# A change to a kernel

A Trainium2 kernel in raw Bass for eight cores. Each change is traced through the code before it is run; then its result is given, and at the end why.

## The inputs

From the reference program:

~~~python
kernel_name = 'mk_sandwich_d1_jaxref_1024_8fa582'
~~~

The reference program's inputs, by name, type and shape, before any split over the cores:

~~~text
L0_attn_x: float32 [8, 4096, 1024]
L0_ffn_slot_init: float32 [64, 1024]
L0_ffn_w1: float32 [2048, 512]
L0_ffn_b1: float32 [512]
L0_ffn_w2: float32 [512, 64]
L0_ffn_b2: float32 [64]
L0_ffn_tau: float32 [1]
L0_ffn_Wih: float32 [3072, 1024]
L0_ffn_Whh: float32 [3072, 1024]
L0_ffn_bih: float32 [3072]
L0_ffn_bhh: float32 [3072]
L0_ffn_wq: float32 [1024, 256]
L0_ffn_bq: float32 [256]
L0_ffn_wk: float32 [1024, 256]
L0_ffn_bk: float32 [256]
L0_ffn_wv: float32 [1024, 1024]
L0_ffn_bv: float32 [1024]
L0_ffn_ln_g: float32 [1024]
L0_ffn_ln_b: float32 [1024]
L0_ffn_wvp: float32 [1024, 1024]
L0_ffn_bvp: float32 [1024]
L0_ffn_wo: float32 [1024, 1024]
L0_ffn_bo: float32 [1024]
~~~

## The kernel

This version passes the check below. Parts that the changes do not touch are left out, as marked.

~~~python
import numpy as np
import ml_dtypes
import concourse.bass as bass
import concourse.mybir as mybir
from concourse.bass_utils import run_bass_kernel_spmd
from contextlib import ExitStack
F32 = mybir.dt.float32
BF16 = mybir.dt.bfloat16
AF = mybir.ActivationFunctionType
OP = mybir.AluOpType
AX = mybir.AxisListType.X
P = 128
NT = 32
NP = NT // 2
D = 1024
H = 512
NS = 64
DQ = 256
# ... lines 19 to 29 stand in the diff
        self.count = 0
        self.ops = []
        self.reached = {}
    def _need(self, need):
        out = []
        for tok in need:
            if tok is None:
                continue
            sem, val = tok
            if self.reached.get(id(sem), 0) < val:
                self.reached[id(sem)] = val
                out.append(tok)
        return out
    def put(self, fn, *need):
        w = self._need(need)
        self.count += 1
        self.ops.append((w, fn, self.sem, 1))
        return (self.sem, self.count)
    def quiet(self, fn, *need):
        self.ops.append((self._need(need), fn, None, 0))
    def dma(self, sem, fn, *need):
        self.ops.append((self._need(need), fn, sem, 16))
        return (sem, 16)
    def wait(self, *need):
        self.ops.append((self._need(need), None, None, 0))
    def play(self, eng):
        for waits, fn, sem, inc in self.ops:
            for s, v in waits:
                eng.wait_ge(s, v)
            if fn is None:
                continue
            ins = fn(eng)
            if sem is not None:
                ins.then_inc(sem, inc)
def _build():
    nc = bass.Bass("TRN2", target_bir_lowering=False)
    def din(name, shp, dt=F32):
        return nc.dram_tensor(name, shp, dt, kind="ExternalInput").ap()
    x_d = din("x", [NT * P, D])
    out_d = nc.dram_tensor("out", [NT * P, D], F32, kind="ExternalOutput").ap()
# ... lines 70 to 76 stand in the diff
    spk_d = din("slotP", [P, H])
    whh_d = din("whh", [3, P, 8 * D])
    wmid_d = din("wmid", [NCHUNK, P, D])
    bih_d = din("bih", [3 * D])
    bhh_d = din("bhh", [3 * D])
    bqk_d = din("bqk", [P, 4])
    bv_d = din("bv", [D])
    lng_d = din("ln_g", [D])
# ... lines 85 to 90 stand in the diff
    x_r = x_d.rearrange("(j p) c -> p j c", p=P)
    out_r = out_d.rearrange("(j p) c -> p j c", p=P)
    def row(ap, n, parts):
        return ap.rearrange("(o j) -> o j", o=1).broadcast_to((parts, n))
    es = ExitStack()
    with es:
        sbt = lambda name, shp, dt=F32: es.enter_context(nc.sbuf_tensor(name, shp, dt))
        nsem = [0]
        def sem(name):
            nsem[0] += 1
            return es.enter_context(nc.semaphore(f"{name}_{nsem[0]}"))
        PE, DV, AC, PO = (Lane(sem(n)) for n in ("pe", "dv", "ac", "po"))
        SP = Lane(None)
        sb_x = sbt("sb_x", [P, NT * D])
        cmat = sbt("cmat", [P, 4 * P], BF16)
        c_e2 = sbt("ce2", [P, NT])
        c_ps = sbt("cps", [P, P])
        alpha = sbt("alpha", [P, NT * NS], BF16)
        gh = sbt("gh", [P, 3 * H])
        sT = sbt("sT", [P, 8 * NS], BF16)
        w2 = sbt("w2_s", [P, 4 * NS], BF16)
        b2b = sbt("b2b", [P, NS])
        mv = sbt("mv", [P, NT * 2])
        nm = sbt("nm", [P, NT])
        r1 = sbt("r1", [P, NT])
        sq = sbt("sqs", [P, NT])
# ... lines 117 to 132 stand in the diff
        R0 = es.enter_context(nc.psum_tensor("R0", [P, D], F32))
        R1 = es.enter_context(nc.psum_tensor("R1", [P, D], F32))
        R2 = es.enter_context(nc.psum_tensor("R2", [P, D], F32))
        R3 = es.enter_context(nc.psum_tensor("R3", [P, D], F32))
        RR = [R0, R1, R2, R3]
        SI = R2[:, 0:H]
        XB = R2[:, H:D].bitcast(BF16)
        BA = R3[:, 0:H]
        BB = R3[:, H:D]
# ... lines 142 to 160 stand in the diff
            return x1b[:, (j % NX1) * D:(j % NX1 + 1) * D]
        def x3s(j):
            return x3b[:, (j % NX3) * D:(j % NX3 + 1) * D]
        xTv = xT[:].rearrange("p (c t k) -> p c t k", t=2, k=P)
        kc = SP.dma(sem("c"), lambda s: s.dma_start(out=cmat[:], in_=cmat_d))
        xin = {}
        def load_x(a, n, *need):
            k = SP.dma(sem("x"), lambda s: s.dma_start(
                out=sb_x[:, a * D:(a + n) * D].rearrange("p (j c) -> p j c", c=D),
                in_=x_r[:, a:a + n, :]), *need)
# ... lines 171 to 240 stand in the diff
            if j >= 2:
                for h in range(2):
                    PE.quiet(lambda e, h=h: e.matmul(R[:, h * H:(h + 1) * H], upr, x1s(j - 2)[:, h * H:(h + 1) * H],
                                                     start=False, stop=False, skip_group_check=True),
                             kx1[j - 2], kx2[j - 2], kq[j - 2])
            if j >= 1:
                for h in range(2):
                    PE.quiet(lambda e, h=h: e.matmul(R[:, h * H:(h + 1) * H], one, x1s(j - 1)[:, h * H:(h + 1) * H],
                                                     start=(j == 1), stop=False, skip_group_check=True),
                             kx1[j - 1], kc)
            PE.quiet(lambda e: e.matmul(R[:, 0:H], tri, x1s(j)[:, 0:H], start=(j == 0), stop=True,
                                        skip_group_check=True), kx1[j], kc)
            kC[j] = PE.put(lambda e: e.matmul(R[:, H:D], tri, x1s(j)[:, H:D], start=(j == 0), stop=True,
                                              skip_group_check=True))
        def sq_c(j):
            kq[j] = AC.put(lambda a: a.activation(junk[:], RR[j % 2][:], AF.Square, scale=1.0 / 32.0,
                                                  accum_out=sq[:, j:j + 1]), kC[j], tt.get("junk"))
            tt["junk"] = kq[j]
        def scale2(j):
            t = PO.put(lambda g: g.tensor_tensor(s2[:, j:j + 1], sq[:, j:j + 1], c_e2[:, j:j + 1], op=OP.add),
                       kq[j], ke2)
            ks2[j] = PO.put(lambda g: g.tensor_tensor(s2[:, j:j + 1], s2[:, j:j + 1], half[:, 0:1], op=OP.pow), t)
        def make_x2(j):
            kx2[j] = DV.put(lambda v: v.scalar_tensor_tensor(xs(j), RR[j % 2][:], s2[:, j:j + 1], xs(j),
                                                             op0=OP.mult, op1=OP.add), ks2[j], kx1[j])
        def sq_x(j):
            kv[j] = AC.put(lambda a: a.activation(junk[:], xs(j), AF.Square, bias=nm[:, j:j + 1],
                                                  accum_out=vr[:, j:j + 1]), kx2[j], tt.get("junk"))
            tt["junk"] = kv[j]
        def make_x3(j):
            t = PO.put(lambda g: g.tensor_scalar(r3[:, j:j + 1], vr[:, j:j + 1], 1.0 / D, EPS,
                                                 op0=OP.mult, op1=OP.add), kv[j])
            t = PO.put(lambda g: g.tensor_tensor(r3[:, j:j + 1], r3[:, j:j + 1], half[:, 0:1], op=OP.pow), t)
            kx3[j] = PO.put(lambda g: g.tensor_scalar(x3s(j), xs(j), nm[:, j:j + 1], r3[:, j:j + 1],
                                                      op0=OP.add, op1=OP.mult),
                            t, kx2[j], ksi.get(j - NX3), kT.get(j - NX3))
        def trans(j):
            for dc in range(8):
                fn = lambda e, dc=dc: e.transpose(XB[:, dc * P:(dc + 1) * P],
                                                  x3s(j)[:, dc * P:(dc + 1) * P], eye)
                if dc < 7:
                    PE.quiet(fn, kx3[j], kxT.get(j - 1))
                else:
                    kT[j] = PE.put(fn)
        def evac_t(j):
            kxT[j] = DV.put(lambda v: v.tensor_copy(xTv[:, :, j % 2, :],
# ... lines 287 to 308 stand in the diff
                    fn = lambda e, t2=t2, jc=jc: e.matmul(
                        BA[:, t2 * NS:(t2 + 1) * NS], htb[:, jc * 2 * P + t2 * P:jc * 2 * P + (t2 + 1) * P],
                        w2[:, jc * NS:(jc + 1) * NS], start=(t2 == 0 and jc == 0), stop=(jc == 3),
                        skip_group_check=True)
# ... lines 313 to 352 stand in the diff
                                               alpha[:, j * NS:(j + 1) * NS], start=(j == 0 and dc == 0),
                                               stop=(j == NT - 1), skip_group_check=True)
                if dc < 7:
                    PE.quiet(fn, kal[j], kx3[j])
                else:
                    ksi[j] = PE.put(fn)
        kgh = {}
        def gate_h(g, bank, *need):
            for dc in range(8):
# ... lines 362 to 368 stand in the diff
                    else:
                        PE.quiet(fn, kwh[g], kst, *need)
# ... lines 371 to 474 stand in the diff
        bvpt = sbm("bvpt", [P, H])
        gt = sbm("gt", [P, H])
        bt = sbm("bt", [P, H])
        bot = sbm("bot", [P, D])
        aT = sbm("aT", [P, NP * P], BF16)
        siT = sbm("siT", [P, H], BF16)
        snb = sbm("snb", [P, H], BF16)
        snT = sbm("snT", [P, 8 * NS], BF16)
# ... lines 483 to 489 stand in the diff
        bqk = sbm("bqk_s", [P, 4])
        ebd = sbm("ebd", [P, P], BF16)
        ebT = sbm("ebT", [P, P], BF16)
        sm = sbm("smx", [P, 16])
        st3 = sbm("st3", [P, 4])
        last_c = kC[NT - 1]
        last_h = khB[NP - 1]
        last_l = kL[NP - 1]
        last_si = ksi[NT - 1]
# ... lines 499 to 521 stand in the diff
                s = src[h * H:(h + 1) * H] if n == H else src
                ks.append(SP.dma(sem(name), lambda e, h=h, s=s: e.dma_start(
                    out=dst[h * NS:(h + 1) * NS, :], in_=row(s, n, NS)), *after_ab))
            return ks
        kspk = SP.dma(sem("spk"), lambda e: e.dma_start(out=spk[:], in_=spk_d), *after_ab)
        kbin = bias2("bin", bihn, bih_d[2 * D:3 * D])
        kbv = bias2("bv", bvt, bv_d)
        kbqk = SP.dma(sem("bqk"), lambda e: e.dma_start(out=bqk[:], in_=bqk_d), *after_ab)
        DN = R1[:, 0:NS]
        for j in range(NT):
            fn = lambda e, j=j: e.matmul(DN, one, alpha[:, j * NS:(j + 1) * NS], start=(j == 0), stop=(j == NT - 1))
            if j < NT - 1:
                PE.quiet(fn, kal[j], kx2[NT - 1])
            else:
                kdn = PE.put(fn, kal[j])
        t = DV.put(lambda v: v.tensor_scalar(dnr[:], DN, 1e-8, None, op0=OP.add), kdn, *after_ab)
        t = DV.put(lambda v: v.reciprocal(dnr[:], dnr[:]), t)
        ksiT = DV.put(lambda v: v.tensor_tensor(
            siT[:].rearrange("p (c s) -> p c s", s=NS), SI.rearrange("p (c s) -> p c s", s=NS),
# ... lines 541 to 554 stand in the diff
                    fn = lambda e, dc=dc, h=h: e.matmul(
                        bank[h * NS:(h + 1) * NS, :], lhs[:, dc * NS:(dc + 1) * NS],
                        wch(c0 + dc)[:, h * H:(h + 1) * H], start=(dc == 0), stop=(dc == 7),
                        skip_group_check=True)
# ... lines 559 to 565 stand in the diff
        feed(8)
        pr = gh[:, 0:H]
        pz = gh[:, H:D]
        hn = gh[:, D:D + H]
        t = DV.put(lambda v: v.tensor_tensor(pr, G_R, pr, op=OP.add), kr, kgh[0])
# ... lines 571 to 577 stand in the diff
        kaT = {}
        def alpha_t(q):
            PT = R0[:, H:D].bitcast(BF16)
            for k in range(4):
                fn = lambda e, k=k: e.transpose(PT[:, k * P:(k + 1) * P],
                                                alpha[:, (4 * q + k) * P:(4 * q + k + 1) * P], eye)
                if k < 3:
                    PE.quiet(fn, kal[8 * q + 7], kx2[NT - 2], kaT.get(q - 1))
                else:
                    t = PE.put(fn)
            kaT[q] = AC.put(lambda a: a.activation(aT[:, 4 * q * P:4 * (q + 1) * P], PT[:, 0:4 * P], AF.Identity),
# ... lines 589 to 591 left out
        kn = proj(G_N, siT, 16, ksiT, kx2[NT - 2])
# ... lines 593 to 597 left out
        ksn = DV.put(lambda v: v.scalar_tensor_tensor(snb[:], pr, 0.5, hn, op0=OP.mult, op1=OP.add), t, *after_ab)
        t = DV.put(lambda v: v.scalar_tensor_tensor(hn, pr, 0.5, hn, op0=OP.mult, op1=OP.add), ksn)
        kspb = DV.put(lambda v: v.tensor_tensor(pz, hn, bvt[:], op=OP.add), t, *kbv)
        def turn(dst, src, ksrc, dup=1):
# ... lines 602 to 611 left out
            return tt["xb"]
        tt["xb"] = kxT[NT - 1]
        ksnT = turn(snT, snb, ksn)
        QK = R0[:, 0:H]
        for m in range(4):
            for dc in range(8):
                c = 24 + dc // 2
                o = (dc % 2) * H + m * P
                fn = lambda e, m=m, dc=dc, c=c, o=o: e.matmul(
                    QK[:, m * NS:(m + 1) * NS], wch(c)[:, o:o + P], snT[:, dc * NS:(dc + 1) * NS],
                    start=(m == 0 and dc == 0), stop=(dc == 7), skip_group_check=True)
# ... lines 623 to 629 stand in the diff
            tq = DV.put(lambda v, k=kc2: v.tensor_scalar(
                qd[:, k * P:(k + 1) * P].rearrange("p (u s) -> p u s", s=NS),
                QK[:, k * NS:(k + 1) * NS].unsqueeze(1).broadcast_to((P, 2, NS)), bqk[:, k:k + 1], 1.0 / 16.0,
                op0=OP.add, op1=OP.mult), kqk, kbqk)
            tk = DV.put(lambda v, k=kc2: v.tensor_scalar(
                kTs[:, k * NS:(k + 1) * NS], QK[:, (2 + k) * NS:(3 + k) * NS], bqk[:, 2 + k:3 + k], None,
                op0=OP.add), kqk, kbqk)
# ... lines 637 to 646 left out
        for h in range(2):
            te = AC.put(lambda a, h=h: a.activation(
                ebd[h * NS:(h + 1) * NS, h * NS:(h + 1) * NS], SC[h * NS:(h + 1) * NS, :], AF.Exp,
                bias=sm[h * NS:(h + 1) * NS, 1:2], accum_out=sm[h * NS:(h + 1) * NS, 2:3]), t, kebd)
# ... lines 651 to 661 left out
        kbo = bias2("bo", bot, bo_d, D)
# ... lines 663 to 679 left out
        kynT = turn(siT, snb, kyn)
        ksv = proj(BA, siT, 36, kynT, kvb)
        feed(4)
        ksvb = DV.put(lambda v: v.tensor_tensor(vb[:], BA, bvpt[:], op=OP.add), ksv, *kbvp)
        ksvT = turn(svT, vb, ksvb, dup=2)
        S2 = R0
        for dc in range(8):
            for h in range(2):
                fn = lambda e, dc=dc, h=h: e.matmul(
                    S2[:, h * H:(h + 1) * H], svT[:, dc * P:(dc + 1) * P], wch(44 + dc)[:, h * H:(h + 1) * H],
                    start=(dc == 0), stop=(dc == 7))
# ... lines 691 to 701 stand in the diff
            if j < NT:
                R = RR[j % 4]
                r = (j % 2) * NS
                for h in range(2):
                    fn = lambda e, h=h, R=R, r=r, j=j: e.matmul(
                        R[:, h * H:(h + 1) * H], aT[r:r + NS, (j // 2) * P:(j // 2 + 1) * P],
                        svd[r:r + NS, h * H:(h + 1) * H], start=True, stop=True)
                    if h == 0:
                        PE.quiet(fn, ksvd, kaT[j // 8], kf.get(j - 4))
# ... lines 711 to 713 left out
                t = AC.put(lambda a, R=R, j=j: a.activation(junk2[:], R[:], AF.Square, scale=1.0 / 32.0,
                                                            accum_out=sq[:, j:j + 1]),
# ... lines 716 to 723 left out
                sout.append(SP.dma(sem("out"), lambda s, j=j: s.dma_start(out=out_r[:, j, :], in_=xs(j)), kf[j]))
        SP.wait(*sout)
# ... lines 726 to 728 left out
        def _(s):
            SP.play(s)
        @blk.gpsimd
        def _(g):
            PO.play(g)
        @blk.vector
        def _(v):
            DV.play(v)
        @blk.scalar
        def _(a):
            AC.play(a)
        @blk.tensor
        def _(e):
# ... lines 742 to 753 left out
def kernel(**inputs):
# ... lines 755 to 759 left out
    pm = lambda w: np.ascontiguousarray(w.reshape(-1, P, w.shape[1]).transpose(1, 0, 2).reshape(P, -1))
    wihT = f["Wih"].T
    whhT = f["Whh"].T
    wqk = np.concatenate([f["wq"], f["wk"]], axis=1)
    wmid = np.concatenate(
        [_chunks(np.ascontiguousarray(wihT[:, g * D:(g + 1) * D])) for g in range(3)]
        + [wqk.reshape(4, 2, P, H).transpose(0, 2, 1, 3).reshape(4, P, D)]
# ... lines 767 to 773 stand in the diff
        "wmid": np.ascontiguousarray(wmid),
        "bih": f["bih"], "bhh": f["bhh"],
        "bqk": np.ascontiguousarray(np.concatenate([f["bq"].reshape(2, P), f["bk"].reshape(2, P)]).T),
        "bv": f["bv"], "ln_g": f["ln_g"], "ln_b": f["ln_b"], "bvp": f["bvp"], "bo": f["bo"],
        "c_mat": cm, "c_e2": e2, "c_ps": ps,
    }
    in_maps = [dict(shared, x=np.ascontiguousarray(x[c])) for c in range(NCORES)]
    res = run_bass_kernel_spmd(nc, in_maps, core_ids=list(range(NCORES)))
    return np.stack([r["out"] for r in res.results], axis=0)
~~~

## The check

Each version is built for the chip and then run in the instruction-level simulator with its race detector on. The run must end, and the outputs must be finite and agree with the reference within bounds. A version can fail by a data race, a semaphore race, a deadlock, NaN or inf, wrong values, a read of memory that it has not written, or a refusal by the build. The simulator fills memory that was never written with NaN and refuses most reads of bytes that still belong to an earlier tile. The race detector takes semaphore waits and drains, with what follows from them, as order. Queue order serves between TensorE's matmuls and transposes, except in the row-tile case below; on another engine it does not order a compute instruction's write after an earlier compute instruction's read, whatever the distance. It also counts as data races, when nothing orders them, two engines on one PSUM bank and 32-partition quadrant, reads included; two matmuls from different row tiles of one tiling mode into one bank and quadrant; and two Pool instructions in which different Q7 cores both read or both write the same 16 partitions, the cores being counted from each operand's start partition. A wait on an engine's compute instruction covers its earlier compute instructions. Most reads of SBUF or PSUM bytes last written under another tensor's name are refused, padding included.

## Change 1, to the kernel above

~~~diff
--- before.py
+++ after.py
@@ -19,11 +19,21 @@
 EPS = 1e-5
 NCORES = 8
 NX1 = 5
-NX3 = 6
-NW = 12
-NSTG = 3
+NX3 = 10
+NW = 6
+NMID = 9
+NSL = NW + NMID
 NCHUNK = 52
-PRE = NW
+BY_TILE = ("stats", "make_x1", "cumsum", "sq_c", "scale2", "make_x2", "sq_x", "make_x3", "trans",
+           "evac_t", "slot_in")
+ORDER = [
+    ("sq_c", 1), ("scale2", 1), ("gelu_b", -2), ("make_x1", 2), ("evac_t", -2), ("hidden_a", -2),
+    ("trans", -1), ("sq_x", 0), ("gelu_a", -2), ("slot_in", -10), ("make_x2", 1), ("evac_t", -1),
+    ("sq_x", 1), ("make_x1", 3), ("make_x3", 0), ("cumsum", 2), ("slot_in", -9), ("logits", -2),
+    ("cumsum", 3), ("hidden_b", -1), ("sq_c", 2), ("stats", 6), ("top", -2), ("scale2", 2),
+    ("exps", -3), ("make_x3", 1), ("shift", -2), ("stats", 7), ("trans", 0), ("make_x2", 2),
+    ("weigh", -3),
+]
 class Lane:
     def __init__(self, sem):
         self.sem = sem
@@ -70,7 +80,7 @@
     w1a_d = din("w1a", [P, 8 * H])
     w1b_d = din("w1b", [P, 8 * H])
     w2_d = din("w2", [P, 4 * NS])
-    b1_d = din("b1", [P, 4])
+    b1_d = din("b1", [H])
     b2_d = din("b2", [NS])
     tau_d = din("tau", [1])
     st_d = din("slotT", [P, 8 * NS])
@@ -85,6 +95,7 @@
     lnb_d = din("ln_b", [D])
     bvp_d = din("bvp", [D])
     bo_d = din("bo", [D])
+    wbf_d = nc.dram_tensor("wbf", [NCHUNK, P, D], BF16, kind="Internal").ap()
     cmat_d = din("c_mat", [P, 4 * P], BF16)
     ce2_d = din("c_e2", [P, NT])
     cps_d = din("c_ps", [P, P])
@@ -117,16 +128,13 @@
         s2 = sbt("s2", [P, NT])
         vr = sbt("vr", [P, NT])
         r3 = sbt("r3", [P, NT])
-        half = sbt("half", [P, 2])
+        half = sbt("half", [P, 4])
         tmp = sbt("tmp", [P, 8])
-        m1 = sbt("m1", [P, 1])
         smT = sbt("smT", [P, 8], BF16)
         smf = sbt("smf", [P, 8])
-        cT = sbt("cT", [P, 4])
-        b1s = sbt("b1s", [P, 4])
+        crow = sbt("crow", [P, H], BF16)
         tau = sbt("tau_s", [P, 1])
-        it4 = sbt("it4", [P, 1])
-        nit4 = sbt("nit4", [P, 1])
+        itau = sbt("itau", [P, 1])
         bn6 = sbt("bn6", [P, 24])
         wsl = sbt("wsl", [P, NW * D], BF16)
         tri, upr, one, eye = (cmat[:, k * P:(k + 1) * P] for k in range(4))
@@ -142,19 +150,22 @@
         ea = ExitStack()
         sba = lambda name, shp, dt=F32: ea.enter_context(nc.sbuf_tensor(name, shp, dt))
         x1b = sba("x1b", [P, NX1 * D], BF16)
+        w1a = sba("w1a_s", [P, 8 * H], BF16)
         junk = sba("junk", [P, D], BF16)
-        w1a = sba("w1a_s", [P, 8 * H], BF16)
         xT = sba("xT", [P, 8 * 2 * P], BF16)
         htb = sba("htb", [P, 4 * 2 * P], BF16)
         x3b = sba("x3b_s", [P, NX3 * D], BF16)
-        Lb = sba("Lb", [P, 2 * NS])
-        tb = sba("tb", [P, 2 * NS])
-        ab = sba("ab", [P, 2 * NS])
-        m8 = sba("m8", [P, 16])
-        nb = sba("nb", [P, 2])
-        zb = sba("zb", [P, 2])
-        rz = sba("rz", [P, 2])
-        w1b = wsl[:, 8 * D:8 * D + 8 * H]
+        Lb = sba("Lb", [P, 2 * 4 * NS])
+        db = sba("db", [P, 4 * NS])
+        eb = sba("eb", [P, 4 * NS])
+        mk = sba("mk", [P, 4 * NS])
+        m8 = sba("m8", [P, 2 * 32])
+        zb = sba("zb", [P, 4])
+        rz = sba("rz", [P, 4])
+        w1b = x3b[:, 6 * D:6 * D + 8 * H]
+        b1r = Lb[0:NS, 0:H]
+        whhs = sb_x[:, 20 * D:32 * D].bitcast(BF16)
+        bihs = sb_x[:, 16 * D:17 * D]
         def xs(j):
             return sb_x[:, j * D:(j + 1) * D]
         def x1s(j):
@@ -171,70 +182,62 @@
             for j in range(a, a + n):
                 xin[j] = k
         load_x(0, 1)
+        load_x(1, 1)
         ke2 = SP.dma(sem("e2"), lambda s: s.dma_start(out=c_e2[:], in_=ce2_d))
-        load_x(1, 1)
-        kb1 = SP.dma(sem("b1"), lambda s: s.dma_start(out=b1s[:], in_=b1_d))
+        load_x(2, 2)
         ktau = SP.dma(sem("tau"), lambda s: s.dma_start(out=tau[:], in_=row(tau_d, 1, P)))
+        kb1 = SP.dma(sem("b1"), lambda s: s.dma_start(out=b1r, in_=row(b1_d, H, NS)))
         kb2 = SP.dma(sem("b2"), lambda s: s.dma_start(out=b2b[:], in_=row(b2_d, NS, P)))
-        load_x(2, 2)
-        load_x(4, 4)
-        load_x(8, 4)
+        for a in range(4, 16, 4):
+            load_x(a, 4)
         kps = SP.dma(sem("ps"), lambda s: s.dma_start(out=c_ps[:], in_=cps_d))
-        kbh = []
+        kbh, kbi = [], []
         for g in range(3):
             for h in range(2):
-                kbh.append(SP.dma(sem("bh"), lambda s, g=g, h=h: s.dma_start(
+                kbh.append(AC.dma(sem("bh"), lambda a, g=g, h=h: a.dma_start(
                     out=gh[h * NS:(h + 1) * NS, g * H:(g + 1) * H],
                     in_=row(bhh_d[g * D + h * H:g * D + (h + 1) * H], H, NS))))
-        kbi = []
         for g in range(2):
             for h in range(2):
-                kbi.append(SP.dma(sem("bi"), lambda s, g=g, h=h: s.dma_start(
-                    out=sb_x[h * NS:(h + 1) * NS, 31 * D + g * H:31 * D + (g + 1) * H],
+                kbi.append(AC.dma(sem("bi"), lambda a, g=g, h=h: a.dma_start(
+                    out=bihs[h * NS:(h + 1) * NS, g * H:(g + 1) * H],
                     in_=row(bih_d[g * D + h * H:g * D + (h + 1) * H], H, NS))))
-        for a in range(12, 28, 4):
-            load_x(a, 4)
         def gdma(name, out, in_, *need):
             return PO.dma(sem(name), lambda g: g.dma_start(out=out, in_=in_), *need)
+        khalf = PO.put(lambda g: g.memset(half[:], -0.5))
+        kcz = PO.put(lambda g: g.memset(crow[:], 0.0))
         kst = gdma("st", sT[:], st_d)
+        kw1a = gdma("w1a", w1a[:], w1a_d, xin[3])
         kw1b = gdma("w1b", w1b, w1b_d)
-        kw1a = gdma("w1a", w1a[:], w1a_d)
         kw2 = gdma("w2", w2[:], w2_d)
-        wslg = wsl[:, 0:8 * D]
-        kwh = {0: gdma("whh", wslg, whh_d[0])}
-        khalf = PO.put(lambda g: g.memset(half[:], -0.5))
+        kwh = {g: gdma("whh", whhs[:, 8 * g * D:8 * (g + 1) * D], whh_d[g]) for g in range(2)}
         t = DV.put(lambda v: v.tensor_reduce(smf[:], sT[:].rearrange("p (c s) -> p c s", s=NS),
                                              axis=AX, op=OP.add), kst)
         ksm = DV.put(lambda v: v.tensor_scalar(smT[:], smf[:], 1.0 / NS, None, op0=OP.mult), t)
-        t = DV.put(lambda v: v.tensor_reduce(tmp[:, 0:1], tau[:], axis=AX, op=OP.max,
-                                             apply_absolute_value=True), ktau)
-        t = DV.put(lambda v: v.tensor_scalar(tmp[:, 1:2], tmp[:, 0:1], 0.1, None, op0=OP.add), t)
-        t = DV.put(lambda v: v.reciprocal(tmp[:, 2:3], tmp[:, 1:2]), t)
-        kit = DV.put(lambda v: v.tensor_scalar(it4[:], tmp[:, 2:3], 0.25, None, op0=OP.mult), t)
-        knit = DV.put(lambda v: v.tensor_scalar(nit4[:], tmp[:, 2:3], -0.25, None, op0=OP.mult), t)
-        kgb = PO.put(lambda g: g.tensor_tensor(gh[:, 0:D], gh[:, 0:D], xs(31), op=OP.add), *kbh, *kbi)
-        load_x(28, 4, kgb)
         kst1, kr1, kx1, kC, kq, ks2, kx2, kv, kr3, kx3 = ({} for _ in range(10))
-        kT, kxT, khA, khB, kg, kL, kLe, kal, ksi = ({} for _ in range(9))
+        kT, kxT, khA, khB, kgA, kgB, kL, kLe, kmx, kd, ke, kal, ksi, kag = ({} for _ in range(14))
         tt = {}
         def stats(j):
             b = bn6[:, (j % 2) * 12:(j % 2) * 12 + 12]
             DV.put(lambda v: v.bn_stats(b[:, 0:6], sb_x[:, j * D:j * D + H]), xin[j])
             t = DV.put(lambda v: v.bn_stats(b[:, 6:12], sb_x[:, j * D + H:(j + 1) * D]))
-            tt["ag", j] = DV.put(lambda v: v.bn_aggr(mv[:, 2 * j:2 * j + 2], b), t)
-        def stats_pair(j):
-            mvp = mv[:, 2 * j:2 * j + 4].rearrange("p (t k) -> p t k", k=2)
-            t = tt["ag", j + 1]
-            kst1[j // 2] = DV.put(lambda v: v.tensor_scalar(nm[:, j:j + 2], mvp[:, :, 0], -1.0, None,
-                                                            op0=OP.mult), t)
-            t = PO.put(lambda g: g.tensor_scalar(r1[:, j:j + 2], mvp[:, :, 1], EPS, 1.0,
-                                                 op0=OP.add, op1=OP.mult), t)
-            kr1[j // 2] = PO.put(lambda g: g.tensor_tensor(r1[:, j:j + 2], r1[:, j:j + 2], half[:],
-                                                           op=OP.pow), t, khalf)
+            kag[j] = DV.put(lambda v: v.bn_aggr(mv[:, 2 * j:2 * j + 2], b), t)
+            n = 2 if j in (1, 3) else 4 if j > 3 and j % 4 == 3 else 0
+            if not n:
+                return
+            a = j - n + 1
+            mvp = mv[:, 2 * a:2 * j + 2].rearrange("p (t k) -> p t k", k=2)
+            kn = DV.put(lambda v: v.tensor_scalar(nm[:, a:j + 1], mvp[:, :, 0], -1.0, None, op0=OP.mult), kag[j])
+            t = PO.put(lambda g: g.tensor_scalar(r1[:, a:j + 1], mvp[:, :, 1], EPS, 1.0,
+                                                 op0=OP.add, op1=OP.mult), kag[j])
+            kr = PO.put(lambda g: g.tensor_tensor(r1[:, a:j + 1], r1[:, a:j + 1], half[:, 0:n],
+                                                  op=OP.pow), t, khalf)
+            for q in range(a, j + 1):
+                kst1[q], kr1[q] = kn, kr
         def make_x1(j):
             kx1[j] = PO.put(lambda g: g.tensor_scalar(x1s(j), xs(j), nm[:, j:j + 1], r1[:, j:j + 1],
                                                       op0=OP.add, op1=OP.mult),
-                            kr1[j // 2], kst1[j // 2], kC.get(j - NX1 + 2))
+                            kr1[j], kst1[j], kC.get(j - NX1 + 2))
         def cumsum(j):
             R = RR[j % 2]
             first = j < 2
@@ -287,22 +290,24 @@
                                                     XB.rearrange("p (c k) -> p c k", k=P)),
                             kT[j], khB.get(j // 2 - 1))
         def hidden(i, bank, jcs, out, *need):
-            n = 0
             for q, jc in enumerate(jcs):
+                ob = bank[:, q * 2 * P:(q + 1) * 2 * P]
                 for dc in range(8):
-                    fn = lambda e, q=q, jc=jc, dc=dc: e.matmul(
-                        bank[:, q * 2 * P:(q + 1) * 2 * P], w1a[:, dc * H + jc * P:dc * H + (jc + 1) * P],
-                        xT[:, dc * 2 * P:(dc + 1) * 2 * P], start=(q == 0 and dc == 0), stop=(dc == 7),
-                        skip_group_check=True)
-                    if q == 1 and dc == 7:
-                        out[i] = PE.put(fn)
-                    else:
-                        PE.quiet(fn, kxT[2 * i], kxT[2 * i + 1], kw1a, *need)
-        def gelu(i, bank, jcs, kh):
-            for q, jc in enumerate(jcs):
-                kg[i, jc] = AC.put(lambda a, q=q, jc=jc: a.activation(
-                    htb[:, jc * 2 * P:(jc + 1) * 2 * P], bank[:, q * 2 * P:(q + 1) * 2 * P], AF.Gelu,
-                    bias=cT[:, jc:jc + 1]), kh[i], kL.get(i - 1), tt["cT"])
+                    PE.quiet(lambda e, jc=jc, dc=dc, ob=ob, q=q: e.matmul(
+                        ob, w1a[:, dc * H + jc * P:dc * H + (jc + 1) * P],
+                        xT[:, dc * 2 * P:(dc + 1) * 2 * P], start=(q == 0 and dc == 0), stop=False,
+                        skip_group_check=True), kxT[2 * i], kxT[2 * i + 1], kw1a, *need)
+                out[i] = PE.put(lambda e, jc=jc, ob=ob: e.matmul(
+                    ob, crow[:, jc * P:(jc + 1) * P], one.unsqueeze(1).broadcast_to((P, 2, P)),
+                    start=False, stop=True, skip_group_check=True), *kcr)
+        def hidden_a(i):
+            hidden(i, BA, (0, 1), khA, kLe.get(i - 1))
+        def hidden_b(i):
+            hidden(i, BB, (2, 3), khB, kgB.get(i - 1), tt.get("ghB"))
+        def gelu_a(i):
+            kgA[i] = AC.put(lambda a: a.activation(htb[:, 0:H], BA, AF.Gelu), khA[i], kL.get(i - 1))
+        def gelu_b(i):
+            kgB[i] = AC.put(lambda a: a.activation(htb[:, H:D], BB, AF.Gelu), khB[i], kL.get(i - 1))
         def logits(i):
             for t2 in range(2):
                 for jc in range(4):
@@ -313,40 +318,49 @@
                     if t2 == 1 and jc == 3:
                         kL[i] = PE.put(fn)
                     else:
-                        PE.quiet(fn, kg[i, 0], kg[i, 1], kg[i, 2], kg[i, 3], kw2)
-        def top_a(i):
+                        PE.quiet(fn, kgA[i], kgB[i], kw2)
+        def Lg(k):
+            return Lb[:, (k % 2) * 4 * NS:(k % 2 + 1) * 4 * NS]
+        def m8g(k, r):
+            v = m8[:, (k % 2) * 32:(k % 2 + 1) * 32].rearrange("p (t k) -> p t k", k=8)
+            return v[:, :, r:r + 1].broadcast_to((P, 4, NS))
+        def by4(ap):
+            return ap.rearrange("p (t s) -> p t s", s=NS)
+        def top(i):
+            k, o = i // 2, (i % 2) * 2 * NS
+            lo = Lg(k)[:, o:o + 2 * NS]
             kLe[i] = DV.put(lambda v: v.tensor_tensor(
-                Lb[:].rearrange("p (t s) -> p t s", s=NS), BA[:, 0:2 * NS].rearrange("p (t s) -> p t s", s=NS),
-                b2b[:].unsqueeze(1).broadcast_to((P, 2, NS)), op=OP.add), kL[i], kb2, tt.get("al"))
+                lo.rearrange("p (t s) -> p t s", s=NS), BA[:, 0:2 * NS].rearrange("p (t s) -> p t s", s=NS),
+                b2b[:].unsqueeze(1).broadcast_to((P, 2, NS)), op=OP.add), kL[i], kb2, kal.get(4 * k - 5))
             for t2 in range(2):
-                t = DV.put(lambda v, t2=t2: v.max(out=m8[:, 8 * t2:8 * t2 + 8], in_=Lb[:, t2 * NS:(t2 + 1) * NS]),
-                           kLe[i])
-            t = DV.put(lambda v: v.tensor_scalar(nb[:], m8[:].rearrange("p (t k) -> p t k", k=8)[:, :, 0],
-                                                 nit4[:], None, op0=OP.mult), t, knit)
-            tt["nb"] = t
-            for t2 in range(2):
-                tt["th"] = AC.put(lambda a, t2=t2: a.activation(
-                    tb[:, t2 * NS:(t2 + 1) * NS], Lb[:, t2 * NS:(t2 + 1) * NS], AF.Tanh,
-                    bias=nb[:, t2:t2 + 1], scale=it4[:]), t, kit, tt.get("al"))
-        def top_b(i):
-            t = DV.put(lambda v: v.tensor_scalar(ab[:], tb[:], -1.0, 1.0, op0=OP.mult, op1=OP.add),
-                       tt["th"], tt.get("sqe"))
-            t = DV.put(lambda v: v.reciprocal(ab[:], ab[:]), t)
-            tt["sqe"] = AC.put(lambda a: a.activation(tb[:], ab[:], AF.Square, bias=tt["m1"], scale=2.0), t,
-                               tt["km1"])
-        def top_c(i):
-            for t2 in range(2):
-                t = DV.put(lambda v, t2=t2: v.scalar_tensor_tensor(
-                    ab[:, t2 * NS:(t2 + 1) * NS], Lb[:, t2 * NS:(t2 + 1) * NS], m8[:, 8 * t2 + 7:8 * t2 + 8],
-                    tb[:, t2 * NS:(t2 + 1) * NS], op0=OP.is_ge, op1=OP.mult, accum_out=zb[:, t2:t2 + 1]),
-                    tt["sqe"])
-            t = DV.put(lambda v: v.reciprocal(rz[:], zb[:]), t)
-            for t2 in range(2):
-                j = 2 * i + t2
-                kal[j] = DV.put(lambda v, t2=t2, j=j: v.tensor_scalar(
-                    alpha[:, j * NS:(j + 1) * NS], ab[:, t2 * NS:(t2 + 1) * NS], rz[:, t2:t2 + 1], None,
-                    op0=OP.mult), t)
-            tt["al"] = kal[2 * i + 1]
+                q = (k % 2) * 32 + (i % 2) * 16 + 8 * t2
+                kmx[i] = DV.put(lambda v, t2=t2, q=q: v.max(out=m8[:, q:q + 8], in_=lo[:, t2 * NS:(t2 + 1) * NS]),
+                                kLe[i])
+        def shift(i):
+            if i % 2:
+                k = i // 2
+                kd[k] = DV.put(lambda v: v.tensor_tensor(by4(db[:]), by4(Lg(k)), m8g(k, 0), op=OP.subtract),
+                               kmx[i], ke.get(k - 1))
+        def exps(i):
+            if i % 2:
+                k = i // 2
+                AC.quiet(lambda a: a.preload_act_table(AF.Exp))
+                ke[k] = AC.put(lambda a: a.activation(eb[:], db[:], AF.Exp, scale=itau[:]), kd[k], kit,
+                               kal.get(4 * k - 1))
+                if k < NT // 4 - 1:
+                    AC.quiet(lambda a: a.preload_act_table(AF.Gelu))
+        def weigh(i):
+            if i % 2:
+                k = i // 2
+                DV.put(lambda v: v.tensor_tensor(by4(mk[:]), by4(Lg(k)), m8g(k, 7), op=OP.is_ge), kmx[i])
+                t = DV.put(lambda v: v.tensor_tensor(eb[:], eb[:], mk[:], op=OP.mult), ke[k], (DV.sem, DV.count))
+                t = DV.put(lambda v: v.tensor_reduce(zb[:], by4(eb[:]), axis=AX, op=OP.add), t)
+                t = DV.put(lambda v: v.reciprocal(rz[:], zb[:]), t)
+                t = DV.put(lambda v: v.tensor_tensor(
+                    by4(alpha[:, 4 * k * NS:4 * (k + 1) * NS]), by4(eb[:]),
+                    rz[:].unsqueeze(2).broadcast_to((P, 4, NS)), op=OP.mult), t)
+                for q in range(4 * k, 4 * k + 4):
+                    kal[q] = t
         def slot_in(j):
             for dc in range(8):
                 fn = lambda e, dc=dc: e.matmul(SI[:, dc * NS:(dc + 1) * NS], x3s(j)[:, dc * P:(dc + 1) * P],
@@ -362,7 +376,7 @@
                 for h in range(2):
                     fn = lambda e, dc=dc, h=h: e.matmul(
                         bank[h * NS:(h + 1) * NS, :], sT[:, dc * NS:(dc + 1) * NS],
-                        wsl[:, dc * D + h * H:dc * D + (h + 1) * H], start=(dc == 0), stop=(dc == 7),
+                        whhs[:, (8 * g + dc) * D + h * H:(8 * g + dc) * D + (h + 1) * H], start=(dc == 0), stop=(dc == 7),
                         skip_group_check=True)
                     if dc == 7 and h == 1:
                         t = PE.put(fn)
@@ -371,104 +385,61 @@
             kgh[g] = DV.put(lambda v: v.tensor_tensor(gh[:, g * H:(g + 1) * H], bank, gh[:, g * H:(g + 1) * H],
                                                       op=OP.add), t, kgb, *kbh)
             return t
-        for qc in range(4):
-            for dc in range(8):
-                fn = lambda e, qc=qc, dc=dc: e.matmul(
-                    BB[:, qc:qc + 1], w1b[:, dc * H + qc * P:dc * H + (qc + 1) * P], smT[:, dc:dc + 1],
-                    start=(qc == 0 and dc == 0), stop=(dc == 7), skip_group_check=True)
-                if qc == 3 and dc == 7:
-                    kcT0 = PE.put(fn)
-                else:
-                    PE.quiet(fn, kw1b, ksm)
-        tt["m1"] = m1[:]
-        tt["km1"] = PO.put(lambda g: g.memset(m1[:], -1.0))
+        for dc in range(8):
+            fn = lambda e, dc=dc: e.matmul(
+                BB[0:NS, :], smT[:, dc:dc + 1].broadcast_to((P, NS)), w1b[:, dc * H:(dc + 1) * H],
+                start=(dc == 0), stop=(dc == 7))
+            if dc == 7:
+                kc0 = PE.put(fn)
+            else:
+                PE.quiet(fn, kw1b, ksm)
+        def const_row():
+            t = DV.put(lambda v: v.tensor_tensor(b1r, BB[0:NS, :], b1r, op=OP.add), kc0, kb1)
+            a = DV.put(lambda v: v.tensor_copy(crow[0:1, :], b1r[0:1, :]), t, kcz)
+            h = DV.put(lambda v: v.tensor_copy(htb[32:33, 0:H], b1r[32:33, :]), t)
+            b = DV.put(lambda v: v.tensor_tensor(crow[32:33, :], b1r[32:33, :], htb[32:33, 0:H], op=OP.subtract),
+                       h, kcz)
+            return a, b
+        def tau_row():
+            t = DV.put(lambda v: v.tensor_reduce(tmp[:, 0:1], tau[:], axis=AX, op=OP.max,
+                                                 apply_absolute_value=True), ktau)
+            t = DV.put(lambda v: v.tensor_scalar(tmp[:, 1:2], tmp[:, 0:1], 0.1, None, op0=OP.add), t)
+            return DV.put(lambda v: v.reciprocal(itau[:], tmp[:, 1:2]), t)
         AC.quiet(lambda a: a.preload_act_table(AF.Gelu))
-        LA = 4
-        for j in range(LA):
-            if j < 2:
-                stats(j)
-            if j == 1:
-                stats_pair(0)
-        make_x1(0)
-        make_x1(1)
-        stats(2)
-        stats(3)
-        stats_pair(2)
-        tt["cT"] = DV.put(lambda v: v.tensor_tensor(cT[:], BB[:, 0:4], b1s[:], op=OP.add), kcT0, kb1)
-        GH_AT = {8: 0, 11: 1, 13: 2}
-        kfree = {}
-        for i in range(NP + 3):
-            p = 2 * i
-            cur = i < NP
-            if cur and p + LA < NT:
-                stats(p + LA)
-            if cur:
-                cumsum(p)
-                sq_c(p)
-                scale2(p)
-            if 1 <= i <= NP:
-                trans(p - 2)
-                evac_t(p - 2)
-            if cur:
-                if p + 2 < NT:
-                    make_x1(p + 2)
-                cumsum(p + 1)
-                sq_c(p + 1)
-            if 1 <= i <= NP:
-                trans(p - 1)
-                evac_t(p - 1)
-            if cur:
-                make_x2(p)
-                scale2(p + 1)
-                if p + 3 < NT:
-                    make_x1(p + 3)
-                sq_x(p)
-            if i >= 3:
-                slot_in(p - 6)
-                slot_in(p - 5)
-            if i in GH_AT:
-                g = GH_AT[i]
-                t = gate_h(g, BB, kg[i - 2, 3])
+        STAGE = dict(stats=stats, make_x1=make_x1, cumsum=cumsum, sq_c=sq_c, scale2=scale2, make_x2=make_x2,
+                     sq_x=sq_x, make_x3=make_x3, trans=trans, evac_t=evac_t, slot_in=slot_in, hidden_a=hidden_a,
+                     hidden_b=hidden_b, gelu_a=gelu_a, gelu_b=gelu_b, logits=logits, top=top, shift=shift,
+                     exps=exps, weigh=weigh)
+        GATE_AT = {4: 0, 6: 1, 8: 2}
+        tw = {}
+        kcast = {}
+        for i in range(-4, NP + 6):
+            if i in GATE_AT:
+                g = GATE_AT[i]
+                t = gate_h(g, BB, kgB[i - 3])
                 tt["ghB"] = kgh[g]
-                if g < 2:
-                    kwh[g + 1] = gdma("whh", wslg, whh_d[g + 1], t)
-                else:
-                    kfree["wsl"] = t
-            if 2 <= i <= NP + 1:
-                logits(i - 2)
-                top_a(i - 2)
-            if 1 <= i <= NP:
-                q = i - 1
-                hidden(q, BA, (0, 1), khA, kLe.get(q - 1), tt["cT"])
-                gelu(q, BA, (0, 1), khA)
-            if cur:
-                make_x2(p + 1)
-                make_x3(p)
-            if 2 <= i <= NP + 1:
-                top_b(i - 2)
-            if 1 <= i <= NP:
-                hidden(q, BB, (2, 3), khB, tt.get("ghB"), kg.get((q - 1, 3)), tt["cT"])
-            if cur:
-                sq_x(p + 1)
-            if 1 <= i <= NP:
-                gelu(q, BB, (2, 3), khB)
-            if cur and p + LA + 1 < NT:
-                stats(p + LA + 1)
-                stats_pair(p + LA)
-            if cur:
-                make_x3(p + 1)
-            if 2 <= i <= NP + 1:
-                top_c(i - 2)
-            if i == 14:
-                for a, b in ((0, 4), (4, 8), (8, NW)):
-                    k = gdma("wm", wsl[:, a * D:b * D].rearrange("p (k c) -> p k c", c=D),
-                             wmid_d[a:b].rearrange("k p c -> p k c"), kfree["wsl"])
-                    for c in range(a, b):
-                        tt["w", c] = k
+                load_x(20 + 4 * g, 4, t)
+            if i == 0:
+                kcr = const_row()
+                kit = tau_row()
+            if i == 1:
+                kgb = PO.put(lambda g: g.tensor_tensor(gh[:, 0:D], gh[:, 0:D], bihs, op=OP.add), *kbh, *kbi)
+                load_x(16, 4, kgb)
+                kwh[2] = gdma("whh", whhs[:, 16 * D:24 * D], whh_d[2])
+            if i == 3:
+                k = gdma("wm", wsl[:].rearrange("p (k c) -> p k c", c=D), wmid_d[0:NW].rearrange("k p c -> p k c"))
+                tw.update((c, k) for c in range(NW))
+            if i in range(4, 10):
+                for c in range(NW + 8 * (i - 4), min(NW + 8 * (i - 3), NCHUNK), 2):
+                    kcast[c] = gdma("cast", wbf_d[c], wmid_d[c])
+            for name, off in ORDER:
+                n = 2 * i + off if name in BY_TILE else i + off
+                if 0 <= n < (NT if name in BY_TILE else NP):
+                    STAGE[name](n)
         ea.close()
         em = ExitStack()
         sbm = lambda name, shp, dt=F32: em.enter_context(nc.sbuf_tensor(name, shp, dt))
-        stg = sbm("stg", [P, NSTG * D])
+        msl = sbm("msl", [P, NMID * D], BF16)
         spk = sbm("spk", [P, H])
         bihn = sbm("bihn", [P, H])
         bvt = sbm("bvt", [P, H])
@@ -483,7 +454,7 @@
         vb = siT
         svT = sbm("svT", [P, 8 * 2 * NS], BF16)
         svd = sbm("svd", [P, D], BF16)
-        svf = stg[:, 0:D]
+        svf = sbm("svf", [P, D])
         dnr = sbm("dnr", [P, NS])
         qd = sbm("qd", [P, 2 * P], BF16)
         kTs = sbm("kTs", [P, 2 * NS], BF16)
@@ -499,23 +470,24 @@
         last_al = kal[NT - 1]
         last_sqx = kv[NT - 1]
         after_ab = (last_h, last_l, last_si, last_al, last_c, last_sqx)
-        kcast, kdma, kuse = {}, {}, {}
-        def stage(c):
-            s = c % NSTG
-            kdma[c] = SP.dma(sem("stg"), lambda e: e.dma_start(out=stg[:, s * D:(s + 1) * D], in_=wmid_d[c]),
-                             *((last_c, last_sqx) if c - PRE < NSTG else (kcast[c - NSTG],)))
-        def cast(c):
-            s = c % NSTG
-            w = c % NW
-            kcast[c] = PO.put(lambda g: g.tensor_scalar(wsl[:, w * D:(w + 1) * D], stg[:, s * D:(s + 1) * D],
-                                                        1.0, 0.0, op0=OP.mult, op1=OP.add), kdma[c], kuse[c - NW])
-            tt["w", c] = kcast[c]
+        kuse = {}
         def wch(c):
-            w = c % NW
-            return wsl[:, w * D:(w + 1) * D]
-        stream = iter(range(PRE, NCHUNK))
-        for c in range(PRE, PRE + NSTG):
-            stage(c)
+            w = c % NSL
+            return wsl[:, w * D:(w + 1) * D] if w < NW else msl[:, (w - NW) * D:(w - NW + 1) * D]
+        def chunk(c):
+            free = (kuse[c - NSL],) if c >= NSL else (last_c,) if (c % NSL) - NW < NX1 else (last_h,)
+            if c in kcast:
+                tw[c] = SP.dma(sem("w"), lambda e: e.dma_start(out=wch(c), in_=wbf_d[c]), kcast[c], *free)
+            else:
+                tw[c] = gdma("w", wch(c), wmid_d[c], *free)
+        for c in range(NW, NSL):
+            chunk(c)
+        stream = iter(range(NSL, NCHUNK))
+        def feed(n):
+            for _ in range(n):
+                c = next(stream, None)
+                if c is not None:
+                    chunk(c)
         def bias2(name, dst, src, n=H):
             ks = []
             for h in range(2):
@@ -541,14 +513,6 @@
             dnr[:].unsqueeze(1).broadcast_to((P, 8, NS)), op=OP.mult), t, last_si)
         AC.quiet(lambda a: a.preload_act_table(AF.Exp), last_al)
         kebd = DV.put(lambda v: v.memset(ebd[:], 0.0))
-        def feed(n):
-            for _ in range(n):
-                c = next(stream, None)
-                if c is None:
-                    return
-                if c not in kdma:
-                    stage(c)
-                cast(c)
         def proj(bank, lhs, c0, klhs, *need):
             for dc in range(8):
                 for h in range(2):
@@ -559,7 +523,7 @@
                     if h == 1:
                         kuse[c0 + dc] = PE.put(fn)
                     else:
-                        PE.quiet(fn, tt["w", c0 + dc], klhs, *need)
+                        PE.quiet(fn, tw[c0 + dc], klhs, *need)
             return kuse[c0 + 7]
         G_R, G_Z, G_N = BA, BB, R0[:, 0:H]
         kr = proj(G_R, siT, 0, ksiT, kLe[NP - 1])
@@ -571,7 +535,7 @@
         t = AC.put(lambda a: a.activation(pr, pr, AF.Tanh, scale=0.5), t)
         t = DV.put(lambda v: v.scalar_tensor_tensor(hn, pr, 1.0, hn, op0=OP.add, op1=OP.mult), t, kgh[2])
         ku = DV.put(lambda v: v.scalar_tensor_tensor(hn, hn, 0.5, bihn[:], op0=OP.mult, op1=OP.add), t, *kbin)
-        kz = proj(G_Z, siT, 8, ksiT, kg[NP - 1, 3])
+        kz = proj(G_Z, siT, 8, ksiT, kgB[NP - 1])
         feed(8)
         t = DV.put(lambda v: v.tensor_tensor(pz, G_Z, pz, op=OP.add), kz, kgh[1])
         kzt = AC.put(lambda a: a.activation(pz, pz, AF.Tanh, scale=0.5), t)
@@ -623,7 +587,7 @@
                 if m == 3 and dc % 2 == 1:
                     kuse[c] = PE.put(fn)
                 else:
-                    PE.quiet(fn, tt["w", c], ksnT, t)
+                    PE.quiet(fn, tw[c], ksnT, t)
         kqk = kuse[27]
         feed(4)
         for kc2 in range(2):
@@ -691,11 +655,11 @@
                 if dc == 7 and h == 1:
                     ks2v = PE.put(fn)
                 else:
-                    PE.quiet(fn, tt["w", 44 + dc], ksvT, tk, kaT[3])
-        t = DV.put(lambda v: v.scalar_tensor_tensor(svf, S2[:], 1.0, bot[:], op0=OP.mult, op1=OP.add,
-                                                    accum_out=sm[:, 11:12]), ks2v, kcast[NCHUNK - 1], *kbo, *after_ab)
+                    PE.quiet(fn, tw[44 + dc], ksvT, tk, kaT[3])
+        t = DV.put(lambda v: v.scalar_tensor_tensor(svf[:], S2[:], 1.0, bot[:], op0=OP.mult, op1=OP.add,
+                                                    accum_out=sm[:, 11:12]), ks2v, *kbo, *after_ab)
         t = DV.put(lambda v: v.tensor_scalar(sm[:, 12:13], sm[:, 11:12], -1.0 / D, None, op0=OP.mult), t)
-        ksvd = DV.put(lambda v: v.tensor_scalar(svd[:], svf, sm[:, 12:13], None, op0=OP.add), t)
+        ksvd = DV.put(lambda v: v.tensor_scalar(svd[:], svf[:], sm[:, 12:13], None, op0=OP.add), t)
         kP, kf = {}, {}
         sout = []
         for j in range(NT + 1):
@@ -767,7 +731,7 @@
         + [_chunks(f[k]) for k in ("wv", "wvp", "wo")], axis=0)
     shared = {
         "w1a": pm(f["w1"][:D]), "w1b": pm(f["w1"][D:]), "w2": pm(f["w2"]),
-        "b1": np.ascontiguousarray(f["b1"].reshape(4, P).T), "b2": f["b2"], "tau": f["tau"],
+        "b1": f["b1"], "b2": f["b2"], "tau": f["tau"],
         "slotT": pm(np.ascontiguousarray(f["slot_init"].T)),
         "slotP": np.concatenate([f["slot_init"][:, :H], f["slot_init"][:, H:]], axis=0),
         "whh": np.stack([pm(np.ascontiguousarray(whhT[:, g * D:(g + 1) * D])) for g in range(3)]),
~~~

### Trace

1. Hunks in diff order.
 - Constants: NX3 6→10, NW 12→6, new NMID/NSL, plus the `ORDER` table.
 - Inputs: `b1` becomes a row; an internal DRAM `wbf` is added.
 - Small tiles: `half` widens; `crow` and `itau` appear; `m1`, `cT`, `b1s`, `it4` and `nit4` go.
 - Phase-A tiles: `x3b` has ten slots, `w1b` aliases its slots 6–9, `b1r` aliases `Lb`, and `whhs`/`bihs` alias `sb_x` tiles 20–31 and 16.
 - Loads: bias DMAs move to the AC lane; tiles 16–31 load late; `stats` groups pairs and quads.
 - `hidden`/`gelu` split into a and b halves, with the bias added by a matmul.
 - Top-k: four tiles at a time, using Exp.
 - `gate_h` reads `whhs`; a constant row is built; the main loop is driven by `ORDER`.
 - Tail: `msl`, `svf`, `chunk`, `tw`, then the host `b1`.

2. Space. Persistent tiles: 131072 + 1024 + 128 + 512 + 4096 + 6144 + 1024 + 512 + 256 + 256 + 768 (six [P,32]) + about 200 of small ones + crow 1024 + wsl 12288 = about 159304. Phase A: 10240 + 8192 + 2048 + 4096 + 2048 + 20480 + 2048 + 3072 + 256 + 32 = 52512. The total is about 211816 bytes. The Trainium skill's SBUF page gives about 208 KiB (212992) usable. It fits by about 1.1 KiB, less a little padding.

3. `w1b = x3b[:, 6 * D:6 * D + 8 * H]` spans 4096 elements, slots 6 to 9. Does make_x3(6) overwrite it under the constant matmuls? It waits on `kx2[j]`, which goes back through the square and scale chain to kC[6] on PE, issued after `kc0`. A wait on PE covers its earlier instructions, so this closes.

4. `b1r` is 64 rows of `Lb`, and 2*4*64 = 512 = H. DV's reads in `const_row` end with token b. `hidden` takes `*kcr`, and top(0) waits on kL[0], which is later on PE. So top's write follows those reads by semaphores. Crow row 0 holds the bf16 high part and row 32 the remainder. All its operands start in quadrant 0 or quadrant 1 consistently, and the remaining rows are zeroed by `kcz`. This closes.

5. `whhs` gate g occupies 8·D bf16, which is 4·D fp32, that is tiles 20+4g to 23+4g. `load_x(20 + 4 * g, 4, t)` waits on the last gate matmul. The gate loads occur at i = 4, 6, 8; stats(20) is issued at i = 7 (2·7+6), stats(24) at 9 and stats(28) at 11. Tokens exist in time. Tile 16 is loaded at i = 1 after `kgb`, which reads `bihs`; stats(16) is at i = 5. This closes.

6. x3 ring. At loop i, make_x3(2i) waits ksi[2i-10], issued earlier in the same `ORDER` pass; make_x3(2i+1) waits ksi[2i-9], also earlier. At i = 5 these are ksi[0] and ksi[1]. slot_in(0) needs kal[0], and weigh(1) runs at i = 4. At the last useful pass, i = 20, slot_in(31) needs group 7, weighed at i = 18. This closes.

7. The hidden halves and xT, by hand. `xTv` has t=2 and evac_t writes `xTv[:, :, j % 2, :]`, so xT holds exactly one pair. Emission order from `ORDER`:
 - i = 1: evac_t(0); trans(1); evac_t(1); hidden_b(0) (offset -1); near the end trans(2) (offset 0).
 - i = 2: gelu_b(0); evac_t(2) (2·2-2); then hidden_a(0) (2-2); then trans(3); gelu_a(0); evac_t(3); logits(0); hidden_b(1).
 Thus pair 0's b half comes one pass before its a half, and evac_t(2) is emitted between them.

8. Does evac_t(2) wait for hidden_a(0)? Its needs are `kT[j], khB.get(j // 2 - 1)`, that is kT[2] and khB[0]. Both are PE tokens from pass i = 1. The token khA[0] is created only when hidden_a(0) is put, immediately after evac_t(2) in emission. Therefore neither evac_t(2) nor any earlier DV instruction can hold a PE token reaching hidden_a(0). Nothing orders the reader before the writer.

9. Does hidden_a(0) perhaps come after evac_t(2) by semaphore instead? Its needs are kxT[0], kxT[1], kw1a, kLe.get(-1) = None, and kcr. The DV tokens are from passes 0 and 1, before evac_t(2). `_need` issues waits only for those values, and no PE instruction is emitted between the two. Neither direction is ordered.

10. The bytes overlap. hidden_a(0) reads `xT[:, dc * 2 * P:(dc + 1) * 2 * P]` for dc 0..7, both t halves, on PE. evac_t(2) writes the t = 0 half of every dc on DV. Once trans(2) has finished, DV may overwrite tile 0's columns with tile 2's while PE streams them.

11. Is this only a first-trip effect? A middle trip, p = 7: evac_t(16) at i = 9 needs kT[16] and khB[7]; hidden_a(7) follows it at i = 9 and needs kxT[14], kxT[15] and kLe[6] (top(6), pass 8). Again unordered. For p = 14, evac_t(30) and hidden_a(14) meet at i = 16. For p = 15 there is no later evac_t. So 15 of the 16 pairs are exposed. The khB wait covered both halves when hidden_b was second; now hidden_a is.

12. Remaining places. BA: hidden_a(i) waits kLe[i-1], and gelu_a is waited on by logits. BB: hidden_b waits `kgB.get(i - 1)` and the gate's `tt["ghB"]`. Both are guarded. In `weigh`, `(DV.sem, DV.count)` orders the mask before the multiply. In the tail, `chunk` waits `last_c` for msl slots over x1b and `last_h` for those over w1a; khB[15] precedes khA[15] on PE, so `last_h` may also be too early for hidden_a(15)'s w1a reads unless a later wait on that queue covers them. That would be a second race of the same origin, met later.

13. Build questions: the `one` operand broadcast to (P, 2, P) against a 2-D output of 256 columns, and the zero-step stationary `smT`, have legal counts (256 and 64 columns). The Trainium skill does not say they are refused.

14. Weighing: the xT write by evac_t(2) against hidden_a(0)'s read is unordered on every schedule and comes early. Corrupted hidden values would also follow, but the race detector should report first. A build refusal is the lesser possibility. The forecast is a data race on xT between DV and PE.

Verdict before the run: it fails with a data race (chance of passing: 3 in 100).

### Result

The version failed with a data race.

~~~text
RaceCondition: Single-core race (core 0)
WRITE(xT) without proper synchronization with prior op READ(xT) which is PE instruction #90, but this WRITE is only synchronized with PE instructions through #80.
Prior Instruction I-2082 :  PE Matmult out=[dt.float32@R3_set+256:[[1024, 128], [1, 256]]] in=[dt.bfloat16@xT_set:[[2048, 128], [1, 256]], dt.bfloat16@w1a_s_set+128:[[4096, 128], [1, 128]]] start_tensor_calc=False stop_tensor_calc=False tile_size=(128, 128) tile_position=(0, 0) 
Current Instruction I-999 : DVE TensorCopy out=[dt.bfloat16@xT_set:[[2048, 128], [256, 8], [1, 128]]] in=[dt.bfloat16@R2_set+1024:[[2048, 128], [1, 1024]]]  update:S[dv_2]++1
~~~

## Trying a fix

Step 8 found it: PE #80 ends trans(2), which is all evac_t(2) waits for; #90 is hidden_a(0), jc=1, dc=0. evac_t must follow khA. Step 12's last_h needs khA too. The gate likewise overwrites BB after hidden_b(i-2), before gelu_b(i-2).

~~~diff
--- before.py
+++ after.py
@@ -28,5 +28,5 @@
            "evac_t", "slot_in")
 ORDER = [
-    ("sq_c", 1), ("scale2", 1), ("gelu_b", -2), ("make_x1", 2), ("evac_t", -2), ("hidden_a", -2),
+    ("sq_c", 1), ("scale2", 1), ("gelu_b", -2), ("make_x1", 2), ("hidden_a", -2), ("evac_t", -2),
     ("trans", -1), ("sq_x", 0), ("gelu_a", -2), ("slot_in", -10), ("make_x2", 1), ("evac_t", -1),
     ("sq_x", 1), ("make_x1", 3), ("make_x3", 0), ("cumsum", 2), ("slot_in", -9), ("logits", -2),
@@ -289,5 +289,5 @@
             kxT[j] = DV.put(lambda v: v.tensor_copy(xTv[:, :, j % 2, :],
                                                     XB.rearrange("p (c k) -> p c k", k=P)),
-                            kT[j], khB.get(j // 2 - 1))
+                            kT[j], khA.get(j // 2 - 1))
         def hidden(i, bank, jcs, out, *need):
             for q, jc in enumerate(jcs):
@@ -415,9 +415,4 @@
         kcast = {}
         for i in range(-4, NP + 6):
-            if i in GATE_AT:
-                g = GATE_AT[i]
-                t = gate_h(g, BB, kgB[i - 3])
-                tt["ghB"] = kgh[g]
-                load_x(20 + 4 * g, 4, t)
             if i == 0:
                 kcr = const_row()
@@ -434,4 +429,9 @@
                     kcast[c] = gdma("cast", wbf_d[c], wmid_d[c])
             for name, off in ORDER:
+                if name == "hidden_b" and i in GATE_AT:
+                    g = GATE_AT[i]
+                    t = gate_h(g, BB, kgB[i - 2])
+                    tt["ghB"] = kgh[g]
+                    load_x(20 + 4 * g, 4, t)
                 n = 2 * i + off if name in BY_TILE else i + off
                 if 0 <= n < (NT if name in BY_TILE else NP):
@@ -465,5 +465,5 @@
         st3 = sbm("st3", [P, 4])
         last_c = kC[NT - 1]
-        last_h = khB[NP - 1]
+        last_h = khA[NP - 1]
         last_l = kL[NP - 1]
         last_si = ksi[NT - 1]
~~~

Swapping hidden_a and evac_t in ORDER makes khA exist when evac_t needs it, and leaves each engine's own order alone; khA[k] follows khB[k] on PE. The gate now runs after gelu_b has read BB and before the next hidden_b. Its reloads still precede stats(20), stats(24) and stats(28), and every token precedes its consumer, so no deadlock appears. Space is unchanged. A fault in the left-out tail is the main remaining risk. Chance of passing: 77 in 100.

The patched version passed the check.

The run shows no remaining reported race, deadlock or wrong value; it was not repeated on a chip. The patch cures the fault. The `last_h` and gate hunks were not tested alone. The cause's "overwrites BB" is too firm: without a wait the gate may overwrite it before gelu_b(i-2) reads. No further place to mend shows.

## Why change 1 failed

The deciding rule comes from the code and the message: a compute instruction's write must be ordered, by waits or drains and what follows from them, after every earlier read of those bytes on another engine, here PE's. Before the change both halves of a pair were emitted in one pass, the BB half second, so `khB` covered both and existed when the next pair's `evac_t` was put. A chip is exposed too, since the Trainium skill's architecture page says engines run in parallel and synchronize only through semaphores.

The gate falls under the same rule, read from the code and not shown by a run. A borrower of BB must wait for the last gelu of what BB holds. The old `gate_h(g, BB, kg[i - 2, 3])` did so.

The trace in hindsight. The forecast was right. Steps 7 to 11 decided it.

Step 12 is false where it says of BB "Both are guarded". `tt["ghB"]` only orders a later hidden_b after the gate's add, which reads BB on DV. At i = 4 `gate_h(g, BB, kgB[i - 3])` waits for kgB[1], yet hidden_b(2) filled BB in pass 3 and gelu_b(2) reads it later in pass 4. No wait puts that read before the gate's matmuls. The patched version runs the gate just before hidden_b(3) and makes it wait for kgB[2].

Step 12's doubt about `last_h` holds by the code as a likely second race, though no run reported it; the patched version uses khA[15]. The first run got past the build, which settles steps 2 and 13.

To carry over. When a schedule table moves one of two readers of a buffer behind the other, check that every overwrite of that buffer, and every later borrower of its bank, is ordered, directly or through other waits, after the reader that is now last, and that any token it waits on already exists when the wait is emitted.
